# A change to a kernel

A Trainium2 kernel in raw Bass. Each change is traced through the code before it is run; then its result is given, and at the end why.

## The inputs

The reference program's inputs, by name, type and shape:

~~~text
x: float32 [4, 96, 32, 32]
L0_conv_weight: float32 [96, 96, 96]
L0_conv_bias: float32 [96]
L0_conv_mask: float32 [96, 96, 96]
L1_conv_in_proj_w: float32 [384, 96]
L1_conv_conv_w: float32 [192, 1, 3, 3]
L1_conv_conv_b: float32 [192]
L1_conv_x_proj_w: float32 [4, 38, 192]
L1_conv_dt_proj_w: float32 [4, 192, 6]
L1_conv_dt_proj_b: float32 [4, 192]
L1_conv_A_log: float32 [4, 192, 16]
L1_conv_Ds: float32 [4, 192]
L1_conv_ln_g: float32 [192]
L1_conv_ln_b: float32 [192]
L1_conv_c1_w: float32 [384, 192, 1, 1]
L1_conv_c1_b: float32 [384]
L1_conv_bn1_g: float32 [384]
L1_conv_bn1_b: float32 [384]
L1_conv_bn1_m: float32 [384]
L1_conv_bn1_v: float32 [384]
L1_conv_c2_w: float32 [384, 1, 3, 3]
L1_conv_c2_b: float32 [384]
L1_conv_bn2_g: float32 [384]
L1_conv_bn2_b: float32 [384]
L1_conv_bn2_m: float32 [384]
L1_conv_bn2_v: float32 [384]
L1_conv_c3_w: float32 [96, 384, 1, 1]
L1_conv_c3_b: float32 [96]
L1_conv_se1_w: float32 [48, 96]
L1_conv_se1_b: float32 [48]
L1_conv_se2_w: float32 [96, 48]
L1_conv_se2_b: float32 [96]
L2_attn_Wqkv: float32 [96, 288]
L2_attn_bqkv: float32 [288]
L2_attn_Wff: float32 [96, 96]
L2_attn_bff: float32 [96]
L2_ffn_W1: float32 [384, 96]
L2_ffn_b1: float32 [384]
L2_ffn_W2: float32 [96, 384]
L2_ffn_b2: float32 [96]
L3_attn_Wqkv: float32 [96, 288]
L3_attn_bqkv: float32 [288]
L3_attn_Wff: float32 [96, 96]
L3_attn_bff: float32 [96]
L3_ffn_W1: float32 [384, 96]
L3_ffn_b1: float32 [384]
L3_ffn_W2: float32 [96, 384]
L3_ffn_b2: float32 [96]
~~~

## The kernel

This version passes the check below. Parts that the changes do not touch are left out, as marked.

~~~python
from contextlib import ExitStack
import numpy as np
import concourse.bass as bass
from concourse import mybir
ALU = mybir.AluOpType
ACT = mybir.ActivationFunctionType
F32 = mybir.dt.float32
I32 = mybir.dt.int32
BF16 = mybir.dt.bfloat16
F16 = mybir.dt.float16
F8 = mybir.dt.float8e5
AX = mybir.AxisListType.X
NB, C, HW = 4, 96, 32
L = HW * HW
HL = L // 2
PW = HW + 2
E, R, N, K = 192, 6, 16, 4
EB = E - 128
Q = 32
HID = 4 * C
NH, D = 6, C // 6
CH = 128
NCH = L // CH
NT = 2 * K
TURNS = 2 * NCH
ONE_ROW, DS_ROW = N + R, N + R + 2
GN_EPS, LN_EPS, BN_EPS, PHI_EPS = 1e-5, 1e-5, 1e-5, 1e-12
LOG_EXP = "natural_log_exp_and_others"
FLAT = 2.0 ** -26
OFF01 = [[(p // 4, Q + 4 * t + p % 4) for p in range(128)] for t in range(8)]
OFF2 = [[(p // 2, 2 * Q + 2 * t + p % 2) for p in range(128)] for t in range(16)]
DIAG = [[[(Q * j + p // 4, Q * j + (p // 4 + 4 * t + p % 4) % Q) for p in range(128)] for t in range(5)] for j in range(3)]
PAIRS = [(OFF01[t], 0) for t in range(8)] + [(OFF2[t], 3) for t in range(16)] \
    + [(DIAG[j][t], j) for j in range(3) for t in range(5)]
NPAIR = len(PAIRS)
NRING = 5
NPC = 3
PCOLS = NPAIR * C // NPC
# ... lines 39 to 41 left out
    seen = set()
    use = np.zeros((128, NPAIR), bool)
    for t, (rows, _) in enumerate(PAIRS):
# ... lines 45 to 52 left out
COLS = {}
NCOL = 0
for _name, _n in (("conv_w", 18), ("conv_b", 2), ("ln_g", 2), ("ln_b", 2), ("Ds", 8), ("c1_b", 3),
                  ("bn1_g", 3), ("bn1_b", 3), ("bn1_m", 3), ("bn1_v", 3), ("c2_w", 27), ("c2_b", 3), ("bn2_g", 3),
                  ("bn2_b", 3), ("bn2_m", 3), ("bn2_v", 3), ("c3_b", 1), ("se1_b", 1), ("se2_b", 1), ("bias0", 1), ("b1_2", 3), ("b1_3", 3),
                  ("A_log", NT * N)):
    COLS[_name] = NCOL
    NCOL += _n
WEIGHTS = [
    ("cols", (128, NCOL), F32), ("pair_w", (128, NPAIR * C), F32), ("pair_m", (128, NPAIR * C), F32),
    ("pair_wt", (128, NPAIR * C), F32), ("pair_mt", (128, NPAIR * C), F32),
    ("w_in", (C, 448), F32), ("w_xp", (128, 512), F32), ("w_dt", (128, 2 * E), F32), ("w_ds", (K, E), F32),
    ("w_c1", (128, 2 * 384), F32), ("w_c3", (128, 3 * C), F32), ("w_se1", (C, 48), F32), ("w_se2", (48, C), F32),
    *((f"w_{n}{i}", (C + 1, C + (n == "q")), F32) for i in (2, 3) for n in "qkvm"), ("w_ff2", (C, C), F32), ("r_b2_2", (1, C), F32),
    ("w_1_2", (C, HID), F32), ("w_2_2", (128, 3 * C), F32),
    ("w_ff3", (C, C), F32), ("r_b2_3", (1, C), F32),
    ("w_1_3", (C, HID), F32), ("w_2_3", (128, 3 * C), F32),
]
CONSTS = [
    ("k_grp", (C, C), F32),
    ("k_id", (128, 128), F32), ("k_tri", (128, 256), F32), ("k_ds", (K, 128), F32), ("k_mark", (128, 2), F32), ("k_head", (C, C), F32),
]
EVENTS = """setup_g setup_w setup_dma pair_dma0 pair_dma1 pair_dma2 pair_wt pair_wm wsym x_in out_dma setup pad_zero pad0_zero
 g0_sum g0_mean g0_nm g0_sq g0_var g0_ve g0_rs g0_xn g1_sum g1_mean g1_nm g1_sq g1_var g1_ve g1_rs g1_xn
 pooled pool_out rep_in ring0 ring1 ring2 ring3 ring4 pair_pp pair_mm l0_out amax_in amax_tr ds_row hs_zero
 inproj in_copied conv xi_sig xi_done x_wh proj tb_nat tb_wh tc_sb
 d_tr d_xb d_mm d_ex d_v ds_sum ds_red flag h_mm h_hs w_g w_gm w_y w_o n_o
 s_mm s_abs s_x s_exp s_u s_t s_dv s_sel s_bc s_act s_step s_acc s_ys s_tr s_out s_own
 lm_st lm_ve lm_rs lm_n lm_tr lm_e lm_u setup_act
 c1_mm c1_act c2_dve c2_act c3_mm t3 se1 se1_r se2 se2_e l1_out
 xt xt_sb ln_st ln_ve ln_rs ln_nm ln_n ga ga_sb xn_tr xn_sb pv pv_sb vk vkm m1 m1s am ams att ao
 b_tr b_x8 up up16 up8 dn dn16 fo res_out fin
 x_moved dve_a act_a dve_b act_b dve_c act_c""".split()
OWN = {"act_a": 1, "act_b": 2, "act_c": 4, "dve_a": 8, "dve_b": 53, "dve_c": 30, "s_own": 11 * NT}
PREPARE = 12
L23_BESIDE = {"in": 3, "conv": 1, "convb": 0.5, "proj": 1.7, "dt": 1, "hs": 1, "wh": 0.8, "nat": 0.8, "ln": 0, "c1": 0, "c2": 0, "se": 0}
L0_BESIDE = {"in": 0, "conv": 0.6, "convb": 0.6, "proj": 0, "dt": 0.3, "hs": 0.3, "wh": 0.4, "nat": 0.4, "ln": 0.5, "c1": 1, "c2": 0.75, "se": 0}
SETUP = 16 * (len([n for n, _, _ in WEIGHTS if not n.startswith("pair")]) + len(CONSTS) - 1)
def hybrid_kernel(nc, x_dram, out_dram, pool_dram, w, k):
    with ExitStack() as ctx:
        def sb(name, shape, dt=F32):
            return ctx.enter_context(nc.sbuf_tensor(name, shape, dt))
        ev = {n: ctx.enter_context(nc.semaphore(n)) for n in EVENTS}
        pa = ctx.enter_context(nc.psum_tensor("pa", [128, L], F32))
        pb = ctx.enter_context(nc.psum_tensor("pb", [128, L], F32))
        pc = ctx.enter_context(nc.psum_tensor("pc", [128, L], F32))
        px = ctx.enter_context(nc.psum_tensor("px", [128, L], F32))
        ps3 = [pa, pb, pa]
        W = {n: sb(n, [shape[0], shape[1]]) for n, shape, _ in WEIGHTS
             if not n.startswith(("pair", "w_1_", "w_2_", "r_"))}
        KC = {n: sb(n, [shape[0], shape[1]], dt) for n, shape, dt in CONSTS}
        b2r = {2: sb("b2r2", [128, C]), 3: sb("b2r3", [128, C])}
        w1q = {2: sb("w1q2", [C, HID], F8), 3: sb("w1q3", [C, HID], F8)}
        w2q = {2: sb("w2q2", [128, 3 * C], F8), 3: sb("w2q3", [128, 3 * C], F8)}
        wsym = sb("wsym", [128, NPAIR * C])
        cols = W["cols"]
        derived = sb("derived", [128, 64])
        tiny = sb("tiny", [128, 64])
        b8 = sb("b8", [128, C + 8], F8)
        stats = sb("stats", [128, 96])
        flag_f = sb("flag_f", [1, 8])
        flag_i = sb("flag_i", [1, 8], I32)
        x0 = sb("x0", [C, L])
        rep = sb("rep", [128, 4 * L])
        pooled = sb("pooled", [C, L])
        pad0 = rep[0:C, 1088:1088 + PW * PW]
        ring = sb("ring", [128, NRING * L])
        xa = sb("xa", [C, L])
        xb = sb("xb", [C, L])
        arena = sb("arena", [128, 25 * L])
        laid = {}
        def lay(name, main, sides, to_end=True):
            due = [0] * len(sides)
            done = [0] * len(sides)
            names = []
            for part in main:
                names.append(part)
                for i, (side, rate) in enumerate(sides):
                    due[i] += rate[part]
                    while done[i] < int(due[i]) and next(side, None):
                        done[i] += 1
            if to_end:
                for i, (side, _) in enumerate(sides):
                    done[i] += sum(1 for _ in side)
            assert laid.setdefault(name, (names, done)) == (names, done), name
        def parts(name, n):
            for _ in range(n):
                yield name
        def run(part):
            for _ in part:
                pass
        def row(buf, i, rows=128):
            return buf[0:rows, i * L:(i + 1) * L]
        def col(name, i=0, rows=128, base=0):
            o = COLS[name] + i
            return cols[base:base + rows, o:o + 1]
        def img(ap):
            return ap.rearrange("p (h w) -> p h w", w=HW)
        def rows(i, n=1, p=128):
            return arena[0:p, int(i * L):int((i + n) * L)]
        def wh(ap):
            return ap.rearrange("p (h w) -> p w h", w=HW)
        def chunk(buf, c):
            return buf[:, c * CH:(c + 1) * CH]
        z = [rows(0), rows(1, 1, EB)]
        xi = [rows(2), rows(3, 1, EB)]
        xw = [rows(22), rows(21, 1, EB)]
        T_b, T_c = rows(4), rows(5)
        VT = rows(6, 6).rearrange("p (i d e) -> p i d e", i=TURNS, d=2)
        XB = rows(12, 4).rearrange("p (i e) -> p i e", i=TURNS)
        HS = rows(16, 1.5).rearrange("p (c e) -> p c e", c=NCH)
        GM = rows(17.5, 1).rearrange("p (i d l) -> p i d l", i=4, d=2)
        DLT = rows(18.5, 1.5).rearrange("p (i d e) -> p i d e", i=4, d=2)
        y34 = [rows(20), rows(21, 1, EB)]
        YS = rows(23, 1.5).rearrange("p (c e) -> p c e", c=NCH)
        u = [rows(4), rows(5, 1, EB)]
        t3 = rows(15, 1, C)
        s_x, s_u, s_t, s_D, s_Dp, s_V, s_S, s_a, s_q, s_g = (rows(6 + i) for i in range(10))
        s_h, s_o, s_sum = rows(18.5), rows(17.5), [rows(20), rows(21, 1, EB)]
        s_pick = rows(24.5, 0.5)[:, 0:128]
        yn = [rows(17.5), rows(18.5, 1, EB)]
        dsum, mv, st = tiny[:, 24:40], stats[:, 80:96].rearrange("p (c t) -> p c t", t=2), stats[:, 32:80]
        staged = {"pair_m": rows(4, 4), "pair_wt": rows(8, 4), "pair_mt": rows(12, 4)}
        D_S1, D_B1, D_S2, D_B2, D_DSA, D_DSB, D_NSE2, D_B1Q, D_B2Q, D_EPS, D_SIG, D_AMAX = 0, 3, 6, 9, 12, 13, 14, 15, 21, 23, 24, 25
        D_ONE, D_LN1 = 31, 50
        D_TMP = 32
        def slot(n, rows=128):
            return ring[0:rows, (n % NRING) * L:(n % NRING + 1) * L]
        def pair_part(buf, i):
            return buf[:, i * PCOLS:(i + 1) * PCOLS]
        def dcol(i, rows=128):
            return derived[0:rows, i:i + 1]
        PH = HW // 2 + 2
# ... lines 186 to 188 left out
        def tap(pad, t, n=HW):
            return pad[:, t // 3:t // 3 + n, t % 3:t % 3 + HW]
# ... lines 191 to 193 left out
        XT = sb("XT", [128, NCH * C])[:, :].rearrange("p (c e) -> p c e", c=NCH)
        XN = sb("XN", [128, NCH * C1])[:, :].rearrange("p (c e) -> p c e", c=NCH)
        wide = sb("wide", [128, 3 * HL + 3 * L // 4])
        XNT = wide[0:C1, 0:L]
# ... lines 198 to 214 left out
        def _(sp):
            def load(s):
                sp.dma_start(x0[:, :], x_dram[bass.ds(s, 1), :, :].rearrange("a c l -> (a c) l")).then_inc(ev["x_in"], 16)
            load(0)
            sp.dma_start(KC["k_grp"][:, :], k["k_grp"][:, :]).then_inc(ev["setup_g"], 16)
            for i in range(NPC):
                for dst, name in ((wsym, "pair_w"), *((b, n) for n, b in staged.items())):
                    sp.dma_start(pair_part(dst, i), pair_part(w[name], i)).then_inc(ev[f"pair_dma{i}"], 16)
            for n in W:
                sp.dma_start(W[n][:, :], w[n][:, :]).then_inc(ev["setup_w"], 16)
            for n, _, _ in CONSTS:
                if n != "k_grp":
                    sp.dma_start(KC[n][:, :], k[n][:, :]).then_inc(ev["setup_w"], 16)
            for i in (2, 3):
                sp.dma_start(b2r[i][:, :], w[f"r_b2_{i}"].broadcast_to([128, C])).then_inc(ev["setup_w"], 16)
                sp.dma_start(xa[:, (i - 2) * HID:(i - 1) * HID], w[f"w_1_{i}"][:, :]).then_inc(ev["setup_w"], 16)
                sp.dma_start(z[0][:, (i - 2) * 3 * C:(i - 1) * 3 * C], w[f"w_2_{i}"][:, :]).then_inc(ev["setup_w"], 16)
            def move(s):
                sp.wait_ge(ev["x_moved"], s)
                sp.wait_ge(ev["g1_sum"], s)
                load(s)
            def pool_rows(at, *steps):
                return bass.AP(tensor=pool_dram.tensor, offset=at * L, ap=[*steps, [1, L]])
# ... lines 238 to 264 left out
            for s in range(NB):
                if s + 1 < NB:
                    spread(s + 1)
                if s + 2 < NB:
                    move(s + 2)
            sp.wait_ge(ev["out_dma"], NB * 16)
        @block.tensor
        def _(pe):
            mm = nc.tensor.matmul
            def group_norm(g, s):
                pe.wait_ge(ev[g + "_sum"], s + 1)
                p, t = g_psum[g], g_tiny[g]
                mm(p[0:C, 0:1], KC["k_grp"][:, :], t[:, 0:1], start=True, stop=True).then_inc(ev[g + "_mean"], 1)
                yield "in"
                pe.wait_ge(ev[g + "_sq"], s + 1)
                mm(p[0:C, 1:2], KC["k_grp"][:, :], t[:, 2:3], start=True, stop=True).then_inc(ev[g + "_var"], 1)
                yield "in"
            def layer0(s):
# ... lines 283 to 285 left out
                for t in range(NPAIR):
                    n = s * NPAIR + t
                    if s == 0 and t % (NPAIR // NPC) == 0:
                        pe.wait_ge(ev["wsym"], t // (NPAIR // NPC) + 1)
                    pe.wait_ge(ev["pair_pp"], n + 1)
                    for h, cs in halves:
# ... lines 292 to 294 left out
                    if n == PREPARE:
                        pe.wait_ge(ev["amax_in"], 1)
                        pe.transpose(pa[0:1, 0:128], derived[:, D_AMAX:D_AMAX + 1], KC["k_id"][:, :]).then_inc(ev["amax_tr"], 1)
                        mm(pb[:, 0:E], KC["k_ds"][:, :], W["w_ds"][:, :], start=True, stop=True).then_inc(ev["ds_row"], 1)
                    yield "layer0"
                yield "layer0"
            def layer1_in(s):
                yield from group_norm("g1", s)
                yield "in"
                pe.wait_ge(ev["g1_xn"], s + 1)
                xn = rows(20, 1, C)
                for i, (dst, m) in enumerate(((pa, 128), (pb, 128), (pa, 128), (pb, 64))):
                    if i >= 2:
                        pe.wait_ge(ev["in_copied"], s * 4 + i - 1)
                    for h in range(2):
                        last = mm(dst[0:m, h * HL:(h + 1) * HL], W["w_in"][:, i * 128:i * 128 + m], xn[:, h * HL:(h + 1) * HL],
                                  start=True, stop=True)
                    last.then_inc(ev["inproj"], 1)
                yield "in"
                yield from parts("conv", 9)
                yield from parts("convb", 9)
                yield from parts("proj", 2)
                pe.wait_ge(ev["xi_done"], s * 3 + 3)
                for h, cs in halves:
                    for t in range(2):
                        mm(ps3[t][:, cs], W["w_xp"][:, t * 128:(t + 1) * 128], xi[0][:, cs], start=True, stop=False)
                        mm(ps3[t][:, cs], W["w_xp"][0:EB, 256 + t * 128:256 + (t + 1) * 128], xi[1][:, cs],
                           start=False, stop=True).then_inc(ev["proj"], 1)
                yield from parts("proj", 4)
                for i in range(TURNS):
                    turn, n = i // NCH, s * TURNS + i
                    g = slice(64 * turn, 64 * turn + 64)
                    p, q = pa[:, i % 2 * HL:i % 2 * HL + E], pb[:, i % 2 * HL:i % 2 * HL + 2 * E + 64]
                    if i >= 2:
                        pe.wait_ge(ev["d_xb"], n - 1)
                    if i == 0:
                        pe.wait_ge(ev["tb_nat"], s * 2 + 2)
                        pe.wait_ge(ev["tb_wh"], s + 1)
                        pe.wait_ge(ev["tc_sb"], s * 2 + 2)
                    if i == NCH:
                        pe.wait_ge(ev["x_wh"], s * 2 + 2)
                    xA, xB = (xi, xw)[turn]
                    pe.transpose(p[:, 0:128], chunk(xA, i % NCH), KC["k_id"][:, :])
                    pe.transpose(p[:, 128:E], chunk(xB, i % NCH), KC["k_id"][0:EB, 0:EB]).then_inc(ev["d_tr"], 1)
                    if i >= 2:
                        pe.wait_ge(ev["d_ex"], n - 1)
                    pe.transpose(q[:, 2 * E:2 * E + 64], chunk(T_b[g, :], i % NCH), KC["k_id"][g, g])
                    mm(q[:, 0:2 * E], chunk(T_b[g, :], i % NCH), W["w_dt"][g, :], start=True, stop=True).then_inc(ev["d_mm"], 1)
                    yield "dt"
                pe.wait_ge(ev["d_ex"], s * TURNS + TURNS)
                mm(pb[0:1, 0:TURNS], KC["k_tri"][:, 127:128], dsum, start=True, stop=True).then_inc(ev["ds_sum"], 1)
                hp = pb[:, HL:HL + E]
                for k in range(NCH - 1):
                    for odd in range(2):
                        c = NCH - 1 - k if odd else k
                        if k:
                            pe.wait_ge(ev["h_hs"], s * 14 + 2 * k - 1 + odd)
                        else:
                            pe.wait_ge(ev["d_v"], s * TURNS + TURNS)
                        for turn in range(2):
                            d, i = 2 * turn + odd, turn * NCH + c
# ... lines 356 to 359 left out
                def gram(q):
                    turn, c = 1 - q // NCH, q % NCH
                    if q:
                        pe.wait_ge(ev["w_gm"], s * TURNS + q)
                    for b in range(2):
                        d = slice(Q * (2 * turn + b), Q * (2 * turn + b) + Q)
                        last = mm(pa[:, b * HL:b * HL + CH], chunk(T_b[d, :], c), chunk(T_c[d, :], c), start=True, stop=True)
                    last.then_inc(ev["w_g"], 1)
# ... lines 368 to 381 left out
                for c in range(NCH):
# ... lines 383 to 385 left out
                    else:
                        pe.wait_ge(ev["w_gm"], s * TURNS + q + 1)
                    if c == 0:
                        pe.wait_ge(ev["w_o"], s * 4 + 4)
# ... lines 390 to 395 left out
                    mm(y[:, 128:E], chunk(y34[1], c), KC["k_id"][0:EB, 0:EB], start=False, stop=False, skip_group_check=True)
                    mm(y, chunk(T_c[0:64, :], c), HS[0:64, c, :], start=False, stop=False)
                    mm(y, g[:, 1, :], VT[:, c, 1, :], start=False, stop=True).then_inc(ev["w_y"], 1)
                    yield "nat"
            def full_scan(s):
                for j in range(NT):
                    d, e, m = j // 2, (0, 128)[j % 2], (128, EB)[j % 2]
                    g = slice(64 * (d // 2), 64 * (d // 2) + 64)
                    for h, cs in halves:
                        last = mm(pa[0:m, cs], W["w_dt"][g, d % 2 * E + e:d % 2 * E + e + m], T_b[g, cs], start=True, stop=True)
                    last.then_inc(ev["s_mm"], 1)
                    pe.wait_ge(ev["s_dv"], s * NT + j + 1)
                    with pe.Fori(0, N) as n:
                        at = s * NT * N + j * N + n
                        pe.wait_ge(ev["s_sel"], at + 1)
                        for p, t in ((pa, T_b), (pb, T_c)):
                            for h, cs in halves:
                                last = mm(p[:, cs], s_pick, t[:, cs], start=True, stop=True)
                        last.then_inc(ev["s_bc"], 1)
                    pe.wait_ge(ev["s_acc"], s * NT + j + 1)
                pe.wait_ge(ev["s_ys"], s + 1)
                for c in range(NCH):
# ... lines 418 to 420 left out
                    pe.transpose(pa[:, o:o + 128], chunk(s_sum[0], c), KC["k_id"][:, :])
                    pe.transpose(pa[:, o + 128:o + E], chunk(s_sum[1], c), KC["k_id"][0:EB, 0:EB]).then_inc(ev["s_tr"], 1)
            def layer1_out(s):
                yield from parts("ln", 4)
# ... lines 425 to 430 left out
                        yield "ln"
                yield from parts("ln", 2)
                for m in range(3):
                    if m == 2:
                        pe.wait_ge(ev["c1_act"], s * 3 + 1)
                    for h, cs in halves:
                        if m == 0:
                            pe.wait_ge(ev["lm_u"], s * 2 + h + 1)
                        mm(ps3[m][:, cs], W["w_c1"][:, m * 128:(m + 1) * 128], u[0][:, cs], start=True, stop=False)
                        last = mm(ps3[m][:, cs], W["w_c1"][0:EB, 384 + m * 128:384 + (m + 1) * 128], u[1][:, cs],
                                  start=False, stop=True)
                    last.then_inc(ev["c1_mm"], 1)
                    yield "c1"
                for m in range(3):
                    yield from parts("c2", (10, 9, 9)[m])
                    pe.wait_ge(ev["c2_act"], s * 3 + m + 1)
                    for h in range(2):
                        last = mm(pa[0:C, h * HL:(h + 1) * HL], W["w_c3"][:, m * C:(m + 1) * C],
                                  c2_acc[m][:, h * HL:(h + 1) * HL], start=(m == 0), stop=(m == 2), skip_group_check=True)
# ... lines 450 to 457 left out
                pe.wait_ge(ev["se1_r"], s + 1)
                mm(pb[0:C, HL:HL + 1], W["w_se2"][:, :], tiny[0:48, 10:11], start=True, stop=True).then_inc(ev["se2"], 1)
                yield "se"
            def attention(i, s):
# ... lines 462 to 494 left out
            def feed_forward(i, s):
# ... lines 496 to 504 left out
                for m in range(3):
                    for h, cs in halves:
                        if m:
                            wait(ev["up16"], 6 * k + 2 * m + h - 1)
                        mm(P23[h], w1q[i][:, m * 128:(m + 1) * 128], x8[:, cs], start=True, stop=True).then_inc(ev["up"], 1)
                    yield from parts("l23", 2)
                yield "l23"
# ... lines 512 to 538 left out
            def sample(s, sides):
                lay(f"in{s}", layer1_in(s), sides, False)
                pe.wait_ge(ev["flag"], s + 1)
                flat = pe.value_load(flag_i[0:1, 0:1], min_val=0, max_val=1)
                with pe.If(flat):
                    pe.sem_inc(ev["s_mm"], NT)
                    pe.sem_inc(ev["s_bc"], NT * N)
                    pe.sem_inc(ev["s_tr"], NCH)
                with pe.Else():
                    full_scan(s)
                lay(f"out{s}", layer1_out(s), sides)
            def beside(s):
                return ([(layers23(s - 1), L23_BESIDE)] if s else []) + ([(layer0(s + 1), L0_BESIDE)] if s + 1 < NB else [])
            pe.wait_ge(ev["setup_g"], 16)
            run(layer0(0))
            pe.wait_ge(ev["setup_w"], SETUP)
            pe.wait_ge(ev["setup"], 1)
            for s in range(NB):
                sample(s, beside(s))
            run(layers23(NB - 1))
        @block.scalar
        def _(act):
# ... lines 561 to 564 left out
            def group_norm(g, s, x, junk, own):
                t = g_tiny[g]
                yield "in"
                act.wait_ge(ev[g + "_nm"], s + 1)
                fn(junk, x, ACT.Square, bias=t[:, 1:2], accum_out=t[:, 2:3]).then_inc(ev[g + "_sq"], 1)
                if g == "g1":
                    fn(xa[:, :], x, ACT.Copy).then_inc(ev["x_moved"], 1)
                yield "in"
                act.wait_ge(ev[g + "_ve"], s + 1)
                own(fn(t[:, 4:5], t[:, 3:4], ACT.Ln), s)
                fn(t[:, 4:5], t[:, 4:5], ACT.Exp, scale=-0.5).then_inc(ev[g + "_rs"], 1)
                yield "in"
            def token_norm(j, s):
                yield "l23"
                act.wait_ge(ev["ln_ve"], j + 1)
                own_c(fn(ln_r, ln_ve, ACT.Ln), s)
                fn(ln_r, ln_r, ACT.Exp, scale=-0.5).then_inc(ev["ln_rs"], 1)
                yield from parts("l23", 2)
                act.wait_ge(ev["ln_nm"], j + 1)
                for c in range(NCH):
                    fn(XN[:, c, 0:C], XT[:, c, :], ACT.Identity, scale=ln_r[:, c:c + 1], bias=ln_nb[:, c:c + 1]).then_inc(ev["ln_n"], 1)
                yield "l23"
            def layer0(s):
                own_a.start()
                act.wait_ge(ev["x_in"], s * 16 + 16)
                yield from group_norm("g0", s, x0[:, :], pooled[:, :], own_a)
                for _ in range(5 + 2 + NPAIR + 1):
                    yield "layer0"
                own_a.end()
            def layer1_in(s):
                own.start()
                yield from group_norm("g1", s, x0[:, :], rows(21, 1, C), own)
                act.wait_ge(ev["pad_zero"], s * 2 + 1)
                act.wait_ge(ev["inproj"], s * 4 + 1)
                fn(pads1[0][:, 1:1 + HW, 1:1 + HW], img(pa[:, :]), ACT.Copy).then_inc(ev["in_copied"], 1)
                act.wait_ge(ev["inproj"], s * 4 + 2)
                n = (PH - 1) * HW
                fn(pads1[1][0:64, 1:PH, 1:1 + HW], img(pb[0:64, 0:n]), ACT.Copy)
                fn(pads1[1][64:128, 0:PH - 1, 1:1 + HW], img(pb[64:128, L - n:L]), ACT.Copy).then_inc(ev["in_copied"], 1)
                act.wait_ge(ev["inproj"], s * 4 + 4)
                fn(z[0], pa[:, :], ACT.Copy).then_inc(ev["in_copied"], 1)
                fn(z[1], pb[0:EB, :], ACT.Copy).then_inc(ev["in_copied"], 1)
                yield "in"
                yield from parts("conv", 9)
# ... lines 609 to 615 left out
                for h, cs in halves:
                    act.wait_ge(ev["proj"], s * 4 + 2 * h + 1)
                    fn(T_b[0:64, cs], pa[0:64, cs], ACT.Identity, bias=KC["k_mark"][0:64, 0:1]).then_inc(ev["tb_nat"], 1)
                    yield "proj"
                fn(T_b[64:128, :].rearrange("p (w h) -> p h w", h=HW), img(pa[64:128, :]), ACT.Identity, bias=KC["k_mark"][64:128, 0:1]) \
                    .then_inc(ev["tb_wh"], 1)
                yield "proj"
                for i in range(TURNS):
                    n = s * TURNS + i
                    act.wait_ge(ev["d_tr"], n + 1)
                    fn(XB[:, i, 0:E], pa[:, i % 2 * HL:i % 2 * HL + E], ACT.Copy).then_inc(ev["d_xb"], 1)
                    act.wait_ge(ev["d_mm"], n + 1)
                    fn(XB[:, i, E:256], pb[:, i % 2 * HL + 2 * E:i % 2 * HL + 2 * E + 64], ACT.Copy)
                    if i >= 4:
                        act.wait_ge(ev["d_v"], n - 3)
                    fn(DLT[:, i % 4, :, :], pb[:, i % 2 * HL:i % 2 * HL + 2 * E].rearrange("p (d e) -> p d e", d=2), ACT.Exp,
                       accum_out=dsum[:, i:i + 1]).then_inc(ev["d_ex"], 1)
                    yield "dt"
                hp = pb[:, HL:HL + E]
                for k in range(NCH - 1):
                    for odd in range(2):
                        act.wait_ge(ev["h_mm"], s * 14 + 2 * k + odd + 1)
# ... lines 638 to 642 left out
                for c in range(NCH):
                    if c % 2:
                        act.wait_ge(ev["w_y"], s * TURNS + c + 1)
                        o, w0 = c // 2 % 2 * HL, (c - 1) * 4
                        fn(wh(y34[0])[:, w0:w0 + 8, :], pb[:, o:o + 2 * CH].rearrange("p (w h) -> p w h", h=HW), ACT.Copy)
# ... lines 648 to 650 left out
                for c in range(NCH):
                    act.wait_ge(ev["w_y"], s * TURNS + NCH + c + 1)
                    o = c % 2 * HL
                    fn(YS[:, c, :], pb[:, o:o + E], ACT.Copy).then_inc(ev["n_o"], 1)
                    yield "nat"
            def full_scan(s):
                for j in range(NT):
# ... lines 658 to 661 left out
                    if j:
                        act.wait_ge(ev["s_acc"], n)
                    fn(s_u[0:m, :], pa[0:m, :], ACT.Abs).then_inc(ev["s_abs"], 1)
                    fn(s_x[0:m, :], pa[0:m, :], ACT.Copy).then_inc(ev["s_x"], 1)
                    act.wait_ge(ev["s_abs"], n + 1)
                    fn(s_u[0:m, :], s_u[0:m, :], ACT.Exp, scale=-1.0).then_inc(ev["s_exp"], 1)
# ... lines 668 to 674 left out
                for c in range(NCH):
                    act.wait_ge(ev["s_tr"], s * NCH + c + 1)
                    fn(YS[:, c, :], pa[:, c % 2 * HL:c % 2 * HL + E], ACT.Copy).then_inc(ev["s_out"], 1)
                nc.scalar.preload_act_table_set(LOG_EXP)
            def layer1_out(s):
# ... lines 680 to 684 left out
                for h, cs in halves:
                    act.wait_ge(ev["lm_tr"], s * 2 + h + 1)
                    for i, (p, m) in enumerate(((pa, 128), (pb, EB))):
                        fn(yn[i][:, cs], p[0:m, cs], ACT.Identity, scale=col("ln_g", i, m), bias=col("ln_b", i, m)).then_inc(ev["lm_e"], 1)
                    yield "ln"
                yield from parts("ln", 2)
                act.wait_ge(ev["pad_zero"], s * 2 + 2)
                for m in range(3):
                    act.wait_ge(ev["c1_mm"], s * 3 + m + 1)
# ... lines 694 to 701 left out
                act.wait_ge(ev["c3_mm"], s + 1)
                fn(t3, pa[0:C, :], ACT.Identity, bias=col("c3_b", 0, C), accum_out=tiny[0:C, 9:10]).then_inc(ev["t3"], 1)
                yield "se"
                act.wait_ge(ev["se1"], s + 1)
                fn(tiny[0:48, 10:11], pb[0:48, 0:1], ACT.Relu, scale=1.0 / L, bias=col("se1_b", 0, 48)).then_inc(ev["se1_r"], 1)
                yield "se"
                act.wait_ge(ev["se2"], s + 1)
                fn(tiny[0:C, 11:12], pb[0:C, HL:HL + 1], ACT.Exp, scale=-1.0, bias=dcol(D_NSE2, C)).then_inc(ev["se2_e"], 1)
                own.end()
                yield "se"
# ... lines 712 to 781 left out
            def beside(s):
                return ([(layers23(s - 1), L23_BESIDE)] if s else []) + ([(layer0(s + 1), L0_BESIDE)] if s + 1 < NB else [])
# ... lines 784 to 787 left out
        def _(dve):
# ... lines 789 to 794 left out
            def newton(own, s, out, first, square, value, part):
                own(v.tensor_tensor(square, square, value, mul), s)
                yield part
                own(v.tensor_scalar(square, square, -0.5, 1.5, mul, add), s)
                yield part
                own(v.tensor_tensor(out, first, square, mul), s)
                yield part
            def group_norm(g, s, x, out, scale, own):
                p, t = g_psum[g], g_tiny[g]
                v.reduce_sum(t[:, 0:1], x, AX).then_inc(ev[g + "_sum"], 1)
                dve.wait_ge(ev[g + "_mean"], s + 1)
                v.tensor_copy(t[:, 1:2], p[0:C, 0:1]).then_inc(ev[g + "_nm"], 1)
                yield "in"
                dve.wait_ge(ev[g + "_var"], s + 1)
                v.tensor_scalar(t[:, 3:4], p[0:C, 1:2], -1.0, GN_EPS, mul, add).then_inc(ev[g + "_ve"], 1)
                yield "in"
                yield "in"
                dve.wait_ge(ev[g + "_rs"], s + 1)
                own(v.tensor_tensor(t[:, 5:6], t[:, 4:5], t[:, 4:5], mul), s)
                run(newton(own, s, t[:, 6:7], t[:, 4:5], t[:, 5:6], t[:, 3:4], "in"))
                if scale != 1.0:
                    own(v.tensor_scalar(t[:, 6:7], t[:, 6:7], scale, None, mul), s)
                if g == "g1":
                    dve.wait_ge(ev["x_moved"], s + 1)
                    x = xa[:, :]
                if g == "g0":
                    dve.wait_ge(ev["pad0_zero"], s * 2 + 2)
                v.tensor_scalar(out, x, t[:, 1:2], t[:, 6:7], add, mul).then_inc(ev[g + "_xn"], 1)
                dve.wait_ge(ev[g + "_xn"], s + 1)
# ... lines 824 to 875 left out
            def depthwise(s, acc, pad, n, i, name, done, part):
                for t in range(9):
                    src, w = tap(pad, t, n), col(name, 9 * i + t)
                    if t == 0:
                        ins = v.tensor_scalar(img(acc), src, w, None, mul)
                    else:
                        ins = v.scalar_tensor_tensor(img(acc), src, w, img(acc), mul, add)
                    if t < 8:
                        own(ins, s)
                    else:
                        ins.then_inc(ev[done], 1)
                    yield part
# ... lines 888 to 913 left out
                def masked(q):
                    dve.wait_ge(ev["w_g"], s * TURNS + q + 1)
                    if q >= 4:
                        dve.wait_ge(ev["w_y"], s * TURNS + q - 3)
                    v.tensor_tensor(GM[:, q % 4, :, :], pa[:, :].rearrange("p (d l) -> p d l", d=2)[:, :, 0:CH],
                                    KC["k_tri"][:, :].rearrange("p (d l) -> p d l", d=2), mul).then_inc(ev["w_gm"], 1)
# ... lines 920 to 959 left out
                        v.tensor_copy(s_pick, KC["k_id"][:, bass.ds(k + Q * d, 1)].broadcast_to([128, 128]))
# ... lines 961 to 1030 left out
            def attention(i, s):
# ... lines 1032 to 1038 left out
                wait(ev["xn_tr"], 2 * k + 1)
                v.tensor_copy(XNT[:, HL:L], P23[1][0:C1, :]).then_inc(ev["xn_sb"], 1)
                yield from parts("l23", 2)
                wait(ev["xn_tr"], 2 * k + 2)
                v.tensor_copy(XNT[:, 0:HL], P23[0][0:C1, :]).then_inc(ev["xn_sb"], 1)
                yield from parts("l23", 2)
                wait(ev["vk"], k + 1)
                v.tensor_tensor(vk_sb, P23[1][0:C, 128:128 + C], KC["k_head"][:, :], mul).then_inc(ev["vkm"], 1)
                yield from parts("l23", 6)
                for h in range(2):
# ... lines 1049 to 1052 left out
            def feed_forward(i, s):
# ... lines 1054 to 1057 left out
                for h, cs in halves:
                    wait(ev["b_tr"], 2 * k + h + 1)
                    v.tensor_copy(x8[:, cs], P23[h][0:C, :], saturate=False).then_inc(ev["b_x8"], 1)
                yield from parts("l23", 3)
                for m in range(3):
# ... lines 1063 to 1074 left out
            def prepare():
                dve.wait_ge(ev["setup_w"], SETUP)
                o = own.k0
                o(v.memset(dcol(D_EPS), LN_EPS))
                o(v.memset(dcol(D_SIG), -float(np.log(PHI_EPS))))
                o(v.memset(dcol(D_ONE), 1.0))
                for i, n in enumerate(("bn1_v", "bn2_v")):
                    last = v.tensor_scalar(derived[:, D_TMP + 3 * i:D_TMP + 3 * i + 3], cols[:, COLS[n]:COLS[n] + 3], BN_EPS, None, add)
                last.then_inc(ev["setup_dma"], 1)
                dve.wait_ge(ev["setup_act"], 1)
                ve, r, t = (derived[:, D_TMP + 6 * i:D_TMP + 6 * i + 6] for i in range(3))
# ... lines 1086 to 1090 left out
                    def three(n):
                        return cols[:, COLS[n]:COLS[n] + 3]
# ... lines 1093 to 1102 left out
                v.reduce_max(dcol(D_AMAX), absA, AX).then_inc(ev["amax_in"], 1)
                for i in (2, 3):
                    o(v.tensor_copy(b8[:, 0:3], cols[:, COLS[f"b1_{i}"]:COLS[f"b1_{i}"] + 3], saturate=False))
                    o(v.tensor_copy(derived[:, D_B1Q + 3 * (i - 2):D_B1Q + 3 * (i - 1)], b8[:, 0:3]))
                    o(v.tensor_copy(b8[:, 8:8 + C], b2r[i][:, :], saturate=False))
                    o(v.tensor_copy(b2r[i][:, :], b8[:, 8:8 + C]))
                    o(v.tensor_copy(w1q[i][:, :], xa[:, (i - 2) * HID:(i - 1) * HID], saturate=False))
                    o(v.tensor_copy(w2q[i][:, :], z[0][:, (i - 2) * 3 * C:(i - 1) * 3 * C], saturate=False))
                o(v.memset(XN[:, :, C:C1], 1.0))
                dve.wait_ge(ev["amax_tr"], 1)
                o(v.reduce_max(flag_f[0:1, 4:5], pa[0:1, 0:128], AX))
                o(v.tensor_scalar(flag_f[0:1, 4:5], flag_f[0:1, 4:5], 1.0, None, ALU.max))
                dve.wait_ge(ev["ds_row"], 1)
                v.tensor_copy(HS, pb[:, 0:E].rearrange("p (c e) -> p c e", c=1).broadcast_to([128, NCH, E])).then_inc(ev["setup"], 1)
            def symmetric(i):
                dve.wait_ge(ev[f"pair_dma{i}"], 64)
                v.tensor_tensor(pair_part(wsym, i), pair_part(wsym, i), pair_part(staged["pair_m"], i), mul).then_inc(ev["pair_wm"], 1)
                dve.wait_ge(ev["pair_wm"], i + 1)
                dve.wait_ge(ev["pair_wt"], i + 1)
                v.tensor_tensor(pair_part(wsym, i), pair_part(wsym, i), pair_part(staged["pair_wt"], i), add).then_inc(ev["wsym"], 1)
            def sample(s, sides):
                lay(f"in{s}", layer1_in(s), sides, False)
# ... lines 1125 to 1136 left out
            def beside(s):
                return ([(layers23(s - 1), L23_BESIDE)] if s else []) + ([(layer0(s + 1), L0_BESIDE)] if s + 1 < NB else [])
            def layers23(s):
                own_c.start()
                yield from parts("l23", 2)
                for i in (2, 3):
                    yield from attention(i, s)
                    yield from feed_forward(i, s)
                yield from parts("l23", 2)
                own_c.end()
# ... lines 1147 to 1151 left out
        def _(pool):
            g = nc.gpsimd
            def edge():
                g.memset(p3[:, 0:PW:PW - 1, :], 0.0).then_inc(ev["pad0_zero"], 1)
                g.memset(p3[:, 1:1 + HW, 0:PW:PW - 1], 0.0).then_inc(ev["pad0_zero"], 1)
            edge()
            for i in range(NPC):
                pool.wait_ge(ev[f"pair_dma{i}"], 64)
                g.tensor_tensor(pair_part(staged["pair_wt"], i), pair_part(staged["pair_wt"], i), pair_part(staged["pair_mt"], i), ALU.mult).then_inc(ev["pair_wt"], 1)
            pool.wait_ge(ev["pair_wt"], NPC)
            pool.wait_ge(ev["setup"], 1)
            for s in range(NB):
                if s + 1 < NB:
                    pool.wait_ge(ev["pair_pp"], (s + 1) * NPAIR)
                    edge()
                g.memset(rows(6, 2), 0.0).then_inc(ev["pad_zero"], 1)
                for i in range(2):
                    pool.wait_ge(ev["xi_done"], s * 3 + 1 + 2 * i)
                    g.tensor_copy(xw[i].rearrange("p (w h) -> p w h", h=HW), wh(xi[i])).then_inc(ev["x_wh"], 1)
                for i in range(TURNS):
                    n = s * TURNS + i
                    pool.wait_ge(ev["d_xb"], n + 1)
                    pool.wait_ge(ev["d_ex"], n + 1)
                    g.tensor_tensor(VT[:, i, :, :], DLT[:, i % 4, :, :], XB[:, i, 0:E].rearrange("p (d e) -> p d e", d=1).broadcast_to([128, 2, E]),
                                    ALU.mult).then_inc(ev["d_v"], 1)
                pool.wait_ge(ev["lm_st"], s + 1)
                g.memset(rows(6, 4)[:, 0:3 * PW * PW], 0.0).then_inc(ev["pad_zero"], 1)
                pool.wait_ge(ev["c2_act"], s * 3 + 3)
class Chain:
    def __init__(self, engine, sem, per):
        self.engine, self.sem, self.per, self.k, self.base = engine, sem, per, 0, 0
    def k0(self, ins):
        ins.then_inc(self.sem, 1)
        self.base += 1
        self.engine.wait_ge(self.sem, self.base)
    def start(self):
        self.k = 0
    def __call__(self, ins, s):
        ins.then_inc(self.sem, 1)
        self.k += 1
        self.engine.wait_ge(self.sem, s * self.per + self.base + self.k)
    def end(self):
        assert self.k == self.per, (self.k, self.per)
def build(nc):
    x = nc.dram_tensor("x_dram", (NB, C, L), F32, kind="ExternalInput").ap()
    w = {n: nc.dram_tensor(n + "_dram", shape, dt, kind="ExternalInput").ap() for n, shape, dt in WEIGHTS}
    k = {n: nc.dram_tensor(n + "_dram", shape, dt, kind="ExternalInput").ap() for n, shape, dt in CONSTS}
    out = nc.dram_tensor("out_dram", (NB, C, L), F32, kind="ExternalOutput").ap()
    pooled = nc.dram_tensor("pool_dram", (3, 2 * Q, L), F32, kind="Internal").ap()
    hybrid_kernel(nc, x, out, pooled, w, k)
def constants():
    f = np.float32
    grp = np.arange(C) // 3
    return {
        "k_grp": np.where(grp[:, None] == grp[None, :], -1.0 / (3 * L), 0.0).astype(f),
        "k_id": np.eye(128, dtype=f),
        "k_tri": np.concatenate([np.triu(np.ones((128, 128), f)), np.tril(np.ones((128, 128), f))], axis=1),
        "k_ds": np.tile((np.arange(128) == DS_ROW).astype(f), (K, 1)),
        "k_mark": np.stack([np.arange(128) % Q == ONE_ROW, np.arange(128) == DS_ROW], axis=1).astype(f),
        "k_head": np.where(np.arange(C)[:, None] // D == np.arange(C)[None, :] // D, D ** -0.5, 0.0).astype(f),
    }
def layout(i):
# ... lines 1214 to 1216 left out
    def put(name, a, at=0, base=0):
        a = np.asarray(a, f).reshape(a.shape[0], -1)
        o = COLS[name] + at
        cols[base:base + a.shape[0], o:o + a.shape[1]] = a
    def put_ab(name, a, n=1):
        put(name, a[:128])
        for b in (0, 64):
            put(name, a[128:], n, b)
    def put_m(name, a, n=1):
        for m in range(3):
            put(name, a[128 * m:128 * (m + 1)], n * m)
# ... lines 1228 to 1256 left out
        out[f"w_1_{l}"] = i[f"L{l}_ffn_W1"].T
        out[f"w_2_{l}"] = i[f"L{l}_ffn_W2"].reshape(C, 3, 128).transpose(2, 1, 0).reshape(128, -1)
    out["cols"] = cols
    c, d, use = pair_index()
    for name, a in (("w", i["L0_conv_weight"]), ("m", i["L0_conv_mask"])):
        a = a.transpose(1, 2, 0)
        out["pair_" + name] = np.where(use[:, :, None], a[c, d], f(0)).reshape(128, -1)
        out["pair_" + name + "t"] = np.where((use & (c != d))[:, :, None], a[d, c], f(0)).reshape(128, -1)
    win = i["L1_conv_in_proj_w"].T
    out["w_in"] = np.concatenate([win[:, :128], win[:, 128:E], win[:, 128:]], axis=1)
    xp = np.zeros((256, 2, K, Q), f)
    xpw = i["L1_conv_x_proj_w"]
    xp[:E, 0, :, 0:N] = xpw[:, R:R + N].transpose(2, 0, 1)
    xp[:E, 0, :, N:N + R] = xpw[:, :R].transpose(2, 0, 1)
    xp[:E, 1, :, 0:N] = xpw[:, R + N:].transpose(2, 0, 1)
    out["w_xp"] = np.concatenate([xp[:128].reshape(128, 256), xp[128:].reshape(128, 256)], axis=1)
    wdt = np.zeros((2, 2, Q, 2, E), f)
    for d in range(K):
        wdt[d // 2, d % 2, N:N + R, d % 2] = i["L1_conv_dt_proj_w"][d].T
        wdt[d // 2, d % 2, ONE_ROW, d % 2] = i["L1_conv_dt_proj_b"][d]
    out["w_dt"] = wdt.reshape(128, 2 * E)
    out["w_ds"] = i["L1_conv_Ds"]
    c1 = np.zeros((256, 2 * E), f)
    c1[:E] = i["L1_conv_c1_w"].reshape(2 * E, E).T
    out["w_c1"] = np.concatenate([c1[:128], c1[128:]], axis=1)
    out["w_c3"] = i["L1_conv_c3_w"].reshape(C, 3, 128).transpose(2, 1, 0).reshape(128, -1)
    out["w_se1"] = i["L1_conv_se1_w"].T
    out["w_se2"] = i["L1_conv_se2_w"].T
    return out
def kernel(**inputs):
    import concourse.bacc as bacc
    from concourse.bass_utils import run_bass_kernel_spmd
    inputs = {n: np.asarray(a) for n, a in inputs.items()}
    nc = bacc.Bacc("TRN2", target_bir_lowering=False, num_devices=1)
    build(nc)
    arrays = {"x": inputs["x"].reshape(NB, C, L), **layout(inputs), **constants()}
    arrays = {n + "_dram": np.ascontiguousarray(a) for n, a in arrays.items()}
    r = run_bass_kernel_spmd(nc, [arrays], core_ids=[0])
    return r.results[0]["out_dram"].reshape(NB, C, HW, HW)
~~~

## The check

Each version is built for the chip and then run in the instruction-level simulator with its race detector on. The run must end, and the outputs must be finite and agree with the reference within bounds. A version can fail by a data race, a semaphore race, a deadlock, NaN or inf, wrong values, a read of memory that it has not written, or a refusal by the build. The simulator fills memory that was never written with NaN and refuses most reads of bytes that still belong to an earlier tile.

## Change 1, to the kernel above

~~~diff
--- before.py
+++ after.py
@@ -61,7 +61,7 @@
 WEIGHTS = [
     ("cols", (128, NCOL), F32), ("pair_w", (128, NPAIR * C), F32), ("pair_m", (128, NPAIR * C), F32),
     ("pair_wt", (128, NPAIR * C), F32), ("pair_mt", (128, NPAIR * C), F32),
-    ("w_in", (C, 448), F32), ("w_xp", (128, 512), F32), ("w_dt", (128, 2 * E), F32), ("w_ds", (K, E), F32),
+    ("w_in", (128, 448), F32), ("w_xp", (128, 512), F32), ("w_dt", (128, 4 * E), F32), ("w_ds", (K, E), F32),
     ("w_c1", (128, 2 * 384), F32), ("w_c3", (128, 3 * C), F32), ("w_se1", (C, 48), F32), ("w_se2", (48, C), F32),
     *((f"w_{n}{i}", (C + 1, C + (n == "q")), F32) for i in (2, 3) for n in "qkvm"), ("w_ff2", (C, C), F32), ("r_b2_2", (1, C), F32),
     ("w_1_2", (C, HID), F32), ("w_2_2", (128, 3 * C), F32),
@@ -72,7 +72,7 @@
     ("k_grp", (C, C), F32),
     ("k_id", (128, 128), F32), ("k_tri", (128, 256), F32), ("k_ds", (K, 128), F32), ("k_mark", (128, 2), F32), ("k_head", (C, C), F32),
 ]
-EVENTS = """setup_g setup_w setup_dma pair_dma0 pair_dma1 pair_dma2 pair_wt pair_wm wsym x_in out_dma setup pad_zero pad0_zero
+EVENTS = """setup_g setup_w setup_dma pair_dma0 pair_dma1 pair_dma2 pair_wt pair_wm wsym x_in out_dma setup pad_zero xn_zero pad0_zero
  g0_sum g0_mean g0_nm g0_sq g0_var g0_ve g0_rs g0_xn g1_sum g1_mean g1_nm g1_sq g1_var g1_ve g1_rs g1_xn
  pooled pool_out rep_in ring0 ring1 ring2 ring3 ring4 pair_pp pair_mm l0_out amax_in amax_tr ds_row hs_zero
  inproj in_copied conv xi_sig xi_done x_wh proj tb_nat tb_wh tc_sb
@@ -99,8 +99,8 @@
         px = ctx.enter_context(nc.psum_tensor("px", [128, L], F32))
         ps3 = [pa, pb, pa]
         W = {n: sb(n, [shape[0], shape[1]]) for n, shape, _ in WEIGHTS
-             if not n.startswith(("pair", "w_1_", "w_2_", "r_"))}
-        KC = {n: sb(n, [shape[0], shape[1]], dt) for n, shape, dt in CONSTS}
+             if not n.startswith(("pair", "w_1_", "w_2_", "r_", "w_ds"))}
+        KC = {n: sb(n, [shape[0], shape[1]], dt) for n, shape, dt in CONSTS if n != "k_ds"}
         b2r = {2: sb("b2r2", [128, C]), 3: sb("b2r3", [128, C])}
         w1q = {2: sb("w1q2", [C, HID], F8), 3: sb("w1q3", [C, HID], F8)}
         w2q = {2: sb("w2q2", [128, 3 * C], F8), 3: sb("w2q3", [128, 3 * C], F8)}
@@ -119,6 +119,7 @@
         ring = sb("ring", [128, NRING * L])
         xa = sb("xa", [C, L])
         xb = sb("xb", [C, L])
+        W["w_ds"], KC["k_ds"] = xb[0:K, 0:E], xb[0:K, HL:HL + 128]
         arena = sb("arena", [128, 25 * L])
         laid = {}
         def lay(name, main, sides, to_end=True):
@@ -150,6 +151,8 @@
             return ap.rearrange("p (h w) -> p h w", w=HW)
         def rows(i, n=1, p=128):
             return arena[0:p, int(i * L):int((i + n) * L)]
+        def full(i):
+            return rows(i, 1, 128)
         def wh(ap):
             return ap.rearrange("p (h w) -> p w h", w=HW)
         def chunk(buf, c):
@@ -165,7 +168,7 @@
         DLT = rows(18.5, 1.5).rearrange("p (i d e) -> p i d e", i=4, d=2)
         y34 = [rows(20), rows(21, 1, EB)]
         YS = rows(23, 1.5).rearrange("p (c e) -> p c e", c=NCH)
-        u = [rows(4), rows(5, 1, EB)]
+        u = z
         t3 = rows(15, 1, C)
         s_x, s_u, s_t, s_D, s_Dp, s_V, s_S, s_a, s_q, s_g = (rows(6 + i) for i in range(10))
         s_h, s_o, s_sum = rows(18.5), rows(17.5), [rows(20), rows(21, 1, EB)]
@@ -302,7 +305,9 @@
                 yield from group_norm("g1", s)
                 yield "in"
                 pe.wait_ge(ev["g1_xn"], s + 1)
-                xn = rows(20, 1, C)
+                if s:
+                    pe.wait_ge(ev["xn_zero"], s)
+                xn = full(20)
                 for i, (dst, m) in enumerate(((pa, 128), (pb, 128), (pa, 128), (pb, 64))):
                     if i >= 2:
                         pe.wait_ge(ev["in_copied"], s * 4 + i - 1)
@@ -318,13 +323,12 @@
                 for h, cs in halves:
                     for t in range(2):
                         mm(ps3[t][:, cs], W["w_xp"][:, t * 128:(t + 1) * 128], xi[0][:, cs], start=True, stop=False)
-                        mm(ps3[t][:, cs], W["w_xp"][0:EB, 256 + t * 128:256 + (t + 1) * 128], xi[1][:, cs],
+                        mm(ps3[t][:, cs], W["w_xp"][:, 256 + t * 128:256 + (t + 1) * 128], full(3)[:, cs],
                            start=False, stop=True).then_inc(ev["proj"], 1)
                 yield from parts("proj", 4)
                 for i in range(TURNS):
                     turn, n = i // NCH, s * TURNS + i
-                    g = slice(64 * turn, 64 * turn + 64)
-                    p, q = pa[:, i % 2 * HL:i % 2 * HL + E], pb[:, i % 2 * HL:i % 2 * HL + 2 * E + 64]
+                    p, q = pa[:, i % 2 * HL:i % 2 * HL + 256], pb[:, i % 2 * HL:i % 2 * HL + 2 * E + 128]
                     if i >= 2:
                         pe.wait_ge(ev["d_xb"], n - 1)
                     if i == 0:
@@ -333,13 +337,15 @@
                         pe.wait_ge(ev["tc_sb"], s * 2 + 2)
                     if i == NCH:
                         pe.wait_ge(ev["x_wh"], s * 2 + 2)
-                    xA, xB = (xi, xw)[turn]
+                    xA, xB = (xi[0], xw[0])[turn], (full(3), xw[1])[turn]
+                    m = (128, EB)[turn]
                     pe.transpose(p[:, 0:128], chunk(xA, i % NCH), KC["k_id"][:, :])
-                    pe.transpose(p[:, 128:E], chunk(xB, i % NCH), KC["k_id"][0:EB, 0:EB]).then_inc(ev["d_tr"], 1)
+                    pe.transpose(p[:, 128:128 + m], chunk(xB, i % NCH), KC["k_id"][0:m, 0:m]).then_inc(ev["d_tr"], 1)
                     if i >= 2:
                         pe.wait_ge(ev["d_ex"], n - 1)
-                    pe.transpose(q[:, 2 * E:2 * E + 64], chunk(T_b[g, :], i % NCH), KC["k_id"][g, g])
-                    mm(q[:, 0:2 * E], chunk(T_b[g, :], i % NCH), W["w_dt"][g, :], start=True, stop=True).then_inc(ev["d_mm"], 1)
+                    if turn == 0:
+                        pe.transpose(q[:, 2 * E:2 * E + 128], chunk(T_b, i), KC["k_id"][:, :])
+                    mm(q[:, 0:2 * E], chunk(T_b, i % NCH), W["w_dt"][:, turn * 2 * E:(turn + 1) * 2 * E], start=True, stop=True).then_inc(ev["d_mm"], 1)
                     yield "dt"
                 pe.wait_ge(ev["d_ex"], s * TURNS + TURNS)
                 mm(pb[0:1, 0:TURNS], KC["k_tri"][:, 127:128], dsum, start=True, stop=True).then_inc(ev["ds_sum"], 1)
@@ -402,7 +408,7 @@
                     d, e, m = j // 2, (0, 128)[j % 2], (128, EB)[j % 2]
                     g = slice(64 * (d // 2), 64 * (d // 2) + 64)
                     for h, cs in halves:
-                        last = mm(pa[0:m, cs], W["w_dt"][g, d % 2 * E + e:d % 2 * E + e + m], T_b[g, cs], start=True, stop=True)
+                        last = mm(pa[0:m, cs], W["w_dt"][g, d // 2 * 2 * E + d % 2 * E + e:d // 2 * 2 * E + d % 2 * E + e + m], T_b[g, cs], start=True, stop=True)
                     last.then_inc(ev["s_mm"], 1)
                     pe.wait_ge(ev["s_dv"], s * NT + j + 1)
                     with pe.Fori(0, N) as n:
@@ -437,7 +443,7 @@
                         if m == 0:
                             pe.wait_ge(ev["lm_u"], s * 2 + h + 1)
                         mm(ps3[m][:, cs], W["w_c1"][:, m * 128:(m + 1) * 128], u[0][:, cs], start=True, stop=False)
-                        last = mm(ps3[m][:, cs], W["w_c1"][0:EB, 384 + m * 128:384 + (m + 1) * 128], u[1][:, cs],
+                        last = mm(ps3[m][:, cs], W["w_c1"][:, 384 + m * 128:384 + (m + 1) * 128], full(1)[:, cs],
                                   start=False, stop=True)
                     last.then_inc(ev["c1_mm"], 1)
                     yield "c1"
@@ -625,7 +631,9 @@
                     act.wait_ge(ev["d_tr"], n + 1)
                     fn(XB[:, i, 0:E], pa[:, i % 2 * HL:i % 2 * HL + E], ACT.Copy).then_inc(ev["d_xb"], 1)
                     act.wait_ge(ev["d_mm"], n + 1)
-                    fn(XB[:, i, E:256], pb[:, i % 2 * HL + 2 * E:i % 2 * HL + 2 * E + 64], ACT.Copy)
+                    if i < NCH:
+                        both = pb[:, i % 2 * HL + 2 * E:i % 2 * HL + 2 * E + 128]
+                        fn(XB[:, i:TURNS:NCH, E:256], both.rearrange("p (t n) -> p t n", t=2), ACT.Copy)
                     if i >= 4:
                         act.wait_ge(ev["d_v"], n - 3)
                     fn(DLT[:, i % 4, :, :], pb[:, i % 2 * HL:i % 2 * HL + 2 * E].rearrange("p (d e) -> p d e", d=2), ACT.Exp,
@@ -1109,6 +1117,9 @@
                     o(v.tensor_copy(w1q[i][:, :], xa[:, (i - 2) * HID:(i - 1) * HID], saturate=False))
                     o(v.tensor_copy(w2q[i][:, :], z[0][:, (i - 2) * 3 * C:(i - 1) * 3 * C], saturate=False))
                 o(v.memset(XN[:, :, C:C1], 1.0))
+                o(v.memset(full(20)[C:128, :], 0.0))
+                for i in (1, 3):
+                    o(v.memset(full(i)[EB:128, :], 0.0))
                 dve.wait_ge(ev["amax_tr"], 1)
                 o(v.reduce_max(flag_f[0:1, 4:5], pa[0:1, 0:128], AX))
                 o(v.tensor_scalar(flag_f[0:1, 4:5], flag_f[0:1, 4:5], 1.0, None, ALU.max))
@@ -1176,6 +1187,9 @@
                                     ALU.mult).then_inc(ev["d_v"], 1)
                 pool.wait_ge(ev["lm_st"], s + 1)
                 g.memset(rows(6, 4)[:, 0:3 * PW * PW], 0.0).then_inc(ev["pad_zero"], 1)
+                pool.wait_ge(ev["pad_zero"], s * 2 + 2)
+                g.memset(full(20)[C:128, :], 0.0).then_inc(ev["xn_zero"], 1)
+                pool.wait_ge(ev["xn_zero"], s + 1)
                 pool.wait_ge(ev["c2_act"], s * 3 + 3)
 class Chain:
     def __init__(self, engine, sem, per):
@@ -1263,18 +1277,19 @@
         out["pair_" + name] = np.where(use[:, :, None], a[c, d], f(0)).reshape(128, -1)
         out["pair_" + name + "t"] = np.where((use & (c != d))[:, :, None], a[d, c], f(0)).reshape(128, -1)
     win = i["L1_conv_in_proj_w"].T
-    out["w_in"] = np.concatenate([win[:, :128], win[:, 128:E], win[:, 128:]], axis=1)
+    out["w_in"] = np.zeros((128, 448), f)
+    out["w_in"][:C] = np.concatenate([win[:, :128], win[:, 128:E], win[:, 128:]], axis=1)
     xp = np.zeros((256, 2, K, Q), f)
     xpw = i["L1_conv_x_proj_w"]
     xp[:E, 0, :, 0:N] = xpw[:, R:R + N].transpose(2, 0, 1)
     xp[:E, 0, :, N:N + R] = xpw[:, :R].transpose(2, 0, 1)
     xp[:E, 1, :, 0:N] = xpw[:, R + N:].transpose(2, 0, 1)
     out["w_xp"] = np.concatenate([xp[:128].reshape(128, 256), xp[128:].reshape(128, 256)], axis=1)
-    wdt = np.zeros((2, 2, Q, 2, E), f)
+    wdt = np.zeros((2, 2, Q, 2, 2, E), f)
     for d in range(K):
-        wdt[d // 2, d % 2, N:N + R, d % 2] = i["L1_conv_dt_proj_w"][d].T
-        wdt[d // 2, d % 2, ONE_ROW, d % 2] = i["L1_conv_dt_proj_b"][d]
-    out["w_dt"] = wdt.reshape(128, 2 * E)
+        wdt[d // 2, d % 2, N:N + R, d // 2, d % 2] = i["L1_conv_dt_proj_w"][d].T
+        wdt[d // 2, d % 2, ONE_ROW, d // 2, d % 2] = i["L1_conv_dt_proj_b"][d]
+    out["w_dt"] = wdt.reshape(128, 4 * E)
     out["w_ds"] = i["L1_conv_Ds"]
     c1 = np.zeros((256, 2 * E), f)
     c1[:E] = i["L1_conv_c1_w"].reshape(2 * E, E).T
~~~

### Trace

**Step 1: hunks in order.**
- `w_in` gets 128 rows, `w_dt` gets 4 * E = 768 columns.
- Event `xn_zero` is added.
- `w_ds` and `k_ds` lose their own buffers and become `xb[0:4, 0:192]` and `xb[0:4, 512:640]`.
- `full(i)` is arena row i on 128 partitions.
- `u` moves from rows 4 and 5 to `z` (rows 0 and 1).
- PE in-projection reads `full(20)` and waits for `xn_zero`.
- The projection reads `full(3)`.
- The turn loop transposes 128 partitions of T_b once and multiplies with full-height `w_dt`.
- `full_scan` gets new `w_dt` columns.
- c1 reads `full(1)`.
- ACT writes two XB turns in one copy.
- `prepare` has three new memsets.
- Pool zeroes `full(20)[96:128]` per sample.
- The host layouts of `w_in` and `w_dt` change.

**Step 2: setup count.** Does SETUP still match? It counts every non-pair weight and all of CONSTS but one. `W["w_ds"] = ...` puts the name back before `for n in W`, and `KC["k_ds"]` is there for the CONSTS loop. Each is still one DMA of 16. The shapes (4, 192) and (4, 128) equal their sources. The count is unchanged.

**Step 3: w_ds and k_ds in xb.** The reader is `mm(pb[:, 0:E], KC["k_ds"]..., W["w_ds"]...)` at n == 12, behind `amax_in`, which DVE raises after `dve.wait_ge(ev["setup_w"], SETUP)`. The bytes have landed. The two ranges are disjoint, and both operands start at partition 0. The w_1 that `prepare` reads is staged in `xa`, not in `xb`. Other writers of xb are in lines left out; none printed precedes `ds_row`.

**Step 4: space.** Per partition `w_dt` adds 1536 B, while `w_ds` and `k_ds` free 768 + 512 B. Growth is 256 B. The complete total includes left-out buffers, so it cannot be formed.

**Step 5: in-projection.** `w_in` rows 96 to 127 are zero from `np.zeros((128, 448), f)`, and the column widths 128 + 64 + 256 give 448. Is `full(20)[96:128]` finite? For s = 0 `o(v.memset(full(20)[C:128, :], 0.0))` precedes the HS copy that raises `setup`, and PE waits for `setup` before sample 0. Partition 96 with 32 partitions is a quadrant. For later samples the row holds finite y34 or the Pool zeros.

**Step 6: Pool memset ordering.** Sample s: y34 is written, PE transposes it through `w_y`, ACT copies with `n_o`, DVE takes the statistics and raises `lm_st`, then Pool passes `lm_st` >= s + 1. All printed y34 accesses are therefore behind it. On the scan branch s_sum goes through `s_tr` and `s_out` likewise. PE at s = 1 waits for `xn_zero` >= 1, at s = 3 for 3; Pool has raised it in the preceding sample, so no cycle forms. DVE's g1 output touches partitions 0 to 95 only, disjoint from the memset. The next y34 writes follow PE work that follows this wait. The home of `c2_acc` is left out; if it were row 20, the memset would collide, but no printed line says so.

**Step 7: Pool self-waits.** `pad_zero` reaches 2s + 2 from Pool's own two memsets per sample. `xn_zero` has one incrementer and a wait for its exact value. No ambiguity.

**Step 8: zero halves of rows 1 and 3.** The memsets on `full(i)[EB:128]` start at partition 64. `w_xp` and `w_c1` come from 256-row zero arrays with E = 192 rows filled, so rows 64 to 127 of their second half are zero. A finite leftover contributes nothing. `z[1]` and `xi[1]` write partitions 0 to 63 only. The w_2 staging is in row 0. PE sees the memsets through `setup`. The convb accumulator is in a left-out line.

**Step 9: turn loop, i = 0.** `p` is pa columns 0 to 255, `q` is pb columns 0 to 511: exactly one bank. The transpose of `full(3)` with the 128 identity fills p 128 to 255; ACT reads only 0 to 191, the real 64. T_b transposes into 384 to 511, then mm into 0 to 383 with `start=True` clears bits, not data, as the Trainium skill's PSUM page states. Both halves of T_b are written, since i == 0 waits for `tb_nat` and `tb_wh`.

**Step 10: i = 7, 8, 15.** At i = 7 ACT writes `XB[:, 7:16:8, 192:256]`, turns 7 and 15, two blocks of 64 matching `(t n)`. T_b partitions 64 to 127 become columns 64 to 127, which is t = 1. At i = 8, m = 64, `xw[1]` has 64 partitions, identity 64 by 64, and no T_b transpose. `w_dt` columns 384 to 767 are used. ACT skips the copy but still waits for `d_mm` before Exp. PE's reuse at i waits for `d_ex` n - 1, which is the Exp of i - 2, and ScalarE is strict FIFO, so the copy ahead is covered.

**Step 11: early XB writes.** Turns 8 to 15 in rows 14 and 15 are written up to eight turns sooner. Could an old reader remain? The previous sample's hp matmuls precede the new transposes on PE, and t3 in row 15 belongs to layer1_out(s - 1), whose DVE result precedes g1. Readers of this sample's XB tails wait for `d_v` or all `d_ex`. Closed by these waits.

**Step 12: w_dt values.** `wdt[d // 2, d % 2, N:N + R, d // 2, d % 2]` has shape (6, 192). Direction 3: partitions 96 + 16 onward, columns 384 + 192. The turn-1 slice 384 to 767 meets zero for directions 0 and 1, so the full contraction adds nothing. `full_scan` at j = 7: d = 3, e = 128, columns 704 to 767, in range and on the matching partitions 64 to 127.

**Step 13: u = z.** The c1 matmul reads `u[0]` and `full(1)` behind `lm_u` for each half. The next z write waits for `inproj` 4(s+1)+4, after c1 in PE order, and matmuls complete in order. An elementwise product in place is sound; the DVE lines that form u are left out, so a separate intermediate kept in u beside z cannot be excluded.

**Step 14: chains.** The three memsets go through `own.k0`, which raises `base` by 3, and later waits add `base`. The per-sample count 53 is untouched. Dropping `g` from layer1_in leaves the printed users: `gram` uses `d`, and the `g[:, 1, :]` form is a tile set in left-out lines.

**Step 15: weighing.** No printed line yields a fault. The riskiest new accesses are in-place `u = z`, covered by `lm_u` and `inproj`, and the Pool memset of row 20, covered by `lm_st` and `xn_zero`. The remaining risk is in left-out lines: a race on row 20 first, wrong values from u second. The forecast is a pass.

Verdict before the run: it passes the check (chance of passing: 77 in 100).

### Result

The version passed the check. It also gave the right result on a Trainium2 chip.

## Why change 1 passed

A near version failed with a data race:

~~~text
RaceCondition: Serialization hazard (Pool instruction with Q7 core 2 writing SBUF partitions 96-111 then Pool instruction with Q7 core 0 writing SBUF partitions 96-111): the earlier instruction is Pool instruction #12 and engine Pool is only synchronized with Pool instructions through #10 when the current instruction issues; two Q7 cores both reading, or both writing, the same 16 SBUF partitions at the same time can corrupt data and hang the Pool engine (seen on trn2 hardware). Make the Pool engine wait for the earlier instruction's completion before it issues the current one.
Earlier instruction:
[cut]
~~~

From that version to this one:

~~~diff
--- before.py
+++ after.py
@@ -73,5 +73,5 @@
     ("k_id", (128, 128), F32), ("k_tri", (128, 256), F32), ("k_ds", (K, 128), F32), ("k_mark", (128, 2), F32), ("k_head", (C, C), F32),
 ]
-EVENTS = """setup_g setup_w setup_dma pair_dma0 pair_dma1 pair_dma2 pair_wt pair_wm wsym x_in out_dma setup pad_zero xn_zero up_zero pad0_zero
+EVENTS = """setup_g setup_w setup_dma pair_dma0 pair_dma1 pair_dma2 pair_wt pair_wm wsym x_in out_dma setup pad_zero xn_zero pad0_zero
  g0_sum g0_mean g0_nm g0_sq g0_var g0_ve g0_rs g0_xn g1_sum g1_mean g1_nm g1_sq g1_var g1_ve g1_rs g1_xn
  pooled pool_out rep_in ring0 ring1 ring2 ring3 ring4 pair_pp pair_mm l0_out amax_in amax_tr ds_row hs_zero
@@ -306,6 +306,6 @@
                 yield "in"
                 pe.wait_ge(ev["g1_xn"], s + 1)
-                pe.wait_ge(ev["xn_zero"], s + 1)
-                pe.wait_ge(ev["up_zero"], 2)
+                if s:
+                    pe.wait_ge(ev["xn_zero"], s)
                 xn = full(20)
                 for i, (dst, m) in enumerate(((pa, 128), (pb, 128), (pa, 128), (pb, 64))):
@@ -1118,4 +1118,7 @@
                     o(v.tensor_copy(w2q[i][:, :], z[0][:, (i - 2) * 3 * C:(i - 1) * 3 * C], saturate=False))
                 o(v.memset(XN[:, :, C:C1], 1.0))
+                o(v.memset(full(20)[C:128, :], 0.0))
+                for i in (1, 3):
+                    o(v.memset(full(i)[EB:128, :], 0.0))
                 dve.wait_ge(ev["amax_tr"], 1)
                 o(v.reduce_max(flag_f[0:1, 4:5], pa[0:1, 0:128], AX))
@@ -1169,7 +1172,4 @@
             pool.wait_ge(ev["pair_wt"], NPC)
             pool.wait_ge(ev["setup"], 1)
-            for i in (1, 3):
-                g.memset(full(i)[EB:128, :], 0.0).then_inc(ev["up_zero"], 1)
-            g.memset(full(20)[C:128, :], 0.0).then_inc(ev["xn_zero"], 1)
             for s in range(NB):
                 if s + 1 < NB:
@@ -1188,5 +1188,7 @@
                 pool.wait_ge(ev["lm_st"], s + 1)
                 g.memset(rows(6, 4)[:, 0:3 * PW * PW], 0.0).then_inc(ev["pad_zero"], 1)
+                pool.wait_ge(ev["pad_zero"], s * 2 + 2)
                 g.memset(full(20)[C:128, :], 0.0).then_inc(ev["xn_zero"], 1)
+                pool.wait_ge(ev["xn_zero"], s + 1)
                 pool.wait_ge(ev["c2_act"], s * 3 + 3)
 class Chain:
~~~

The weak place is Pool writing one group of 16 partitions from operands with different start partitions. Cores are counted from the operand's start. `g.memset(full(20)[C:128, :], 0.0)` starts at 96, so core 0 writes 96-111. The 128-partition memset of `rows(6, 4)` before it starts at 0, so core 6 writes them. The added `pool.wait_ge(ev["pad_zero"], s * 2 + 2)` makes Pool wait for that memset. `pool.wait_ge(ev["xn_zero"], s + 1)` holds back later Pool work, including the next `g.memset(rows(6, 2), 0.0)`.

The near version cleared `full(i)[EB:128, :]` for rows 1 and 3 on Pool, start 64, so core 2 wrote 96-111. `full(20)[C:128, :]` followed with no wait, core 0 on the same partitions. That matches the message's "core 2" then "core 0". The earlier one is likely the row 3 memset, since Pool was synchronized only through #10 and #12 is named. The rows differ, so byte overlap was not needed.

The passing version moves these three setup memsets to DVE in `prepare`. The overlap rule comes from the message; the GPSIMD page adds that consecutive Pool instructions are no barrier between cores. The unguarded per-sample memsets were not reached in that run; their failure is not run.

The trace in hindsight. The forecast was right, but the deciding hazard was not tested. Step 7 quoted Pool's own waits and checked only counts ("No ambiguity"); step 6 ordered the row 20 memset against y34 users. Neither asked which Q7 core writes 96-111, and step 15 credits `xn_zero` without that reason and omits the `pad_zero` wait. The result settles, for the simulator and the one chip result, the doubts left in step 6 (home of `c2_acc`), step 13 (how u is formed in z) and step 3 (other xb writers), and step 8's convb accumulator. Those rested on left-out lines, as did step 14's origin of `g[:, 1, :]`.

To carry over. When a change adds Pool compute instructions on partition slices, work out the Q7 core for each 16 partitions from each operand's start.
